# A change to a kernel

A Trainium2 kernel in Tile for eight cores. Each change is traced through the code before it is run; then its result is given, and at the end why.

## The inputs

From the reference program:

~~~python
kernel_name = 'mk_sandwich_d1_jaxref_r8_b0f2b5'
~~~

The reference program's inputs, by name, type and shape, before any split over the cores:

~~~text
L0_attn_x: bfloat16 [8, 256, 256]
L0_attn_Wq: bfloat16 [256, 256]
L0_attn_Wk: bfloat16 [256, 64]
L0_attn_Wv: bfloat16 [256, 64]
L0_attn_Wo: bfloat16 [256, 256]
L0_attn_b_out: bfloat16 [256]
L0_ffn_w_router: bfloat16 [8, 256]
L0_ffn_wg: bfloat16 [8, 640, 256]
L0_ffn_wu: bfloat16 [8, 640, 256]
L0_ffn_wd: bfloat16 [8, 256, 640]
L0_ffn_sg: bfloat16 [2, 640, 256]
L0_ffn_su: bfloat16 [2, 640, 256]
L0_ffn_sd: bfloat16 [2, 256, 640]
~~~

## The kernel

This version passes the check below.

~~~python
import numpy as np
import concourse.bass as bass
from concourse import mybir
F32 = mybir.dt.float32
BF = mybir.dt.bfloat16
H16 = mybir.dt.float16
ACT = mybir.ActivationFunctionType
ALU = mybir.AluOpType
AX = mybir.AxisListType
T, D, NH, NG, HD = 256, 256, 32, 8, 8
E, I = 8, 640
PMAX = 60000.0
FALLBACK = True
SCALE = 1.0 / np.sqrt(8.0)
NEG = -1.0e30
def input_shard_spec():
    return {"L0_attn_x": (("core_a", "core_b", "hbm"), None, None)}
def _consts():
    h = np.zeros((128, 1664), np.float32)
    h[:, 0:128] = np.eye(128)
    inv = 1.0 / 10000.0 ** (np.arange(0, HD, 2, dtype=np.float32) / HD)
    fr = np.outer(np.arange(T, dtype=np.float32), inv)
    p = np.arange(128)
    h[:, 128:128 + T] = np.cos(fr).T[p % 4]
    h[:, 128 + T:128 + 2 * T] = np.sin(fr).T[p % 4] * np.where(p % 8 < 4, -1.0, 1.0)[:, None]
    for k in range(4):
        h[:, 640 + 128 * k:768 + 128 * k] = ((p % 32) // 8 == k)[:, None]
        h[:, 1152 + 128 * k:1280 + 128 * k] = (p // 32 == k)[:, None]
    sel = np.zeros((128, 4, 128), np.float32)
    for j in range(4):
        for g in range(4):
            for d in range(8):
                sel[32 * g + 8 * j + d, j, 32 * g + d] = 1.0
    f = np.zeros((128, 142), np.float32)
    f[:, 0:128] = np.eye(128)
    for k in range(4):
        f[:, 128 + k] = (p % 32) // 8 == k
    f[:, 132] = p % 32 != 8
    f[:, 133] = -1.0 * (p % 32 == 8)
    for k in range(4):
        f[:, 134 + k] = p // 32 == k
    for tb in range(2):
        f[:, 138 + tb] = (p + 128 * tb) * 2.0 ** -7 + 2.0 ** -14
    b = np.zeros((128, 256), np.float32)
    b[:, 0:128] = np.where(p[None, :] > p[:, None], NEG, 0.0)
    b[:, 128:] = np.eye(128)
    return h, sel.reshape(128, 512), f, b
def kernel(tc, ins, outs):
    nc = tc.nc
    x_d = ins["L0_attn_x"]
    h_np, sel_np, f_np, b_np = _consts()
    import ml_dtypes
    ch_d = nc.inline_tensor(h_np.astype(np.float16), name="ch16")
    cs_d = nc.inline_tensor(sel_np.astype(np.float16), name="csel")
    cf_d = nc.inline_tensor(f_np, name="cf32")
    cb_d = nc.inline_tensor(b_np.astype(ml_dtypes.bfloat16), name="cbf")
    SYNC = mybir.DependencyInfo(mybir.DependencyClass.Sync, mybir.DependencyReason.DATA)
    with tc.sbuf_pool(name="w", bufs=1) as wp, tc.sbuf_pool(name="wk", bufs=3) as wk, \
            tc.psum_pool(name="ps", bufs=3) as ps:
        BUFS = {"s2": 3, "ms": 1, "pv": 1}
        def P(shape, dt, tag):
            return ps.tile(shape, dt, tag=tag, name=tag, bufs=BUFS[tag])
        def S2():
            return P([128, 2, 512], F32, "s2")
        MANUAL = {mybir.EngineType.PE, mybir.EngineType.Activation, mybir.EngineType.DVE, mybir.EngineType.Pool}
        msched = tc.manual_schedule(engines=MANUAL)
        msched.__enter__()
        wz = wp.tile([128, 512], H16, name="wz")
        nc.vector.memset(wz[:], 0.0)
        wbank = P([128, 512], F32, "pv")
        def warm(n):
            for _ in range(n):
                nc.tensor.matmul(wbank[:], lhsT=wz[:, 0:128], rhs=wz[:], start=True, stop=True, skip_group_check=True)
        x_sb = wp.tile([128, 2, D], BF, name="x_sb")
        wq = wp.tile([128, 2, 256], BF, name="wq")
        wkk = wp.tile([128, 2, 64], BF, name="wkk")
        wv = wp.tile([128, 2, 64], BF, name="wv")
        ch = wp.tile([128, 640], H16, name="ch")
        cm = wp.tile([128, 2, 4, 128], H16, name="cm")
        cf = wp.tile([128, f_np.shape[1]], F32, name="cf")
        cb = wp.tile([128, 256], BF, name="cb")
        cs = wp.tile([128, 4, 128], H16, name="cs")
        wo = wp.tile([128, 2, 256], BF, name="wo")
        bo = wp.tile([1, 256], BF, name="bo")
        wr = wp.tile([8, 256], BF, name="wr")
        nc.sync.dma_start(out=x_sb[:, 0, :], in_=x_d[0, 0:128])
        nc.scalar.dma_start(out=wkk[:], in_=ins["L0_attn_Wk"].rearrange("(k p) c -> p k c", p=128))
        nc.sync.dma_start(out=wq[:], in_=ins["L0_attn_Wq"].rearrange("(k p) c -> p k c", p=128))
        nc.scalar.dma_start(out=ch[:], in_=ch_d[:, 0:640])
        nc.sync.dma_start(out=x_sb[:, 1, :], in_=x_d[0, 128:256])
        nc.scalar.dma_start(out=cm[:].rearrange("p a j t -> p (a j t)"), in_=ch_d[:, 640:1664])
        nc.sync.dma_start(out=wv[:], in_=ins["L0_attn_Wv"].rearrange("(k p) c -> p k c", p=128))
        def late_loads():
            nc.gpsimd.dma_start(out=wo[:], in_=ins["L0_attn_Wo"].rearrange("(k p) c -> p k c", p=128))
            nc.gpsimd.dma_start(out=bo[:], in_=ins["L0_attn_b_out"].rearrange("(o c) -> o c", o=1))
            nc.gpsimd.dma_start(out=cf[:], in_=cf_d[:, :])
            nc.gpsimd.dma_start(out=cb[:], in_=cb_d[:, :])
            nc.gpsimd.dma_start(out=wr[:], in_=ins["L0_ffn_w_router"][:, :])
            nc.gpsimd.dma_start(out=cs[:].rearrange("p j m -> p (j m)"), in_=cs_d[:, :])
        identh = ch[:, 0:128]
        cosT = ch[:, 128:128 + T]
        sinT = ch[:, 128 + T:128 + 2 * T]
        ident32 = cf[:, 0:128]
        lo = cf[:, 138:140]
        maskb = cb[:, 0:128]
        identb = cb[:, 128:256]
        nc.scalar.preload_act_table(ACT.Exp)
        nhalf = wp.tile([128, 2], F32, name="nhalf")
        nc.gpsimd.memset(nhalf[:], -0.5)
        econ = wp.tile([128, 8], F32, name="econ")
        nc.gpsimd.memset(econ[:], float(np.exp(1.0)))
        va = wp.tile([128, 2, NG, 9], H16, name="va")
        nc.gpsimd.memset(va[:, :, :, 8:9], 1.0)
        ones = wp.tile([1, 128], BF, name="ones")
        nc.gpsimd.memset(ones[:], 1.0)
        onec = wp.tile([128, 1], BF, name="onec")
        nc.gpsimd.memset(onec[:], 1.0)
        rank = wp.tile([128, 8], F32, name="rank")
        for e in range(8):
            nc.gpsimd.memset(rank[:, e:e + 1], float(8 - e))
        warm(9)
        def ln_stats(src, name):
            mv = wk.tile([128, 2], F32, name=name + "mv")
            ve = wk.tile([128, 1], F32, name=name + "ve")
            rs = wk.tile([128, 1], F32, name=name + "rs")
            st = wk.tile([128, 6], F32, name=name + "st")
            first = nc.vector.bn_stats(out=st[:], in_=src)
            nc.vector.bn_aggr(out=mv[:], in_=st[:])
            nc.vector.tensor_scalar_add(out=ve[:], in0=mv[:, 1:2], scalar1=1e-5)
            nc.gpsimd.tensor_tensor(out=rs[:], in0=ve[:], in1=nhalf[:, 0:1], op=ALU.pow)
            return mv, rs, first
        wqk = wp.tile([128, 2, 2, 2, 256], BF, name="wqk")
        xnT = wp.tile([128, 2, T], H16, name="xnT")
        v1 = wq[:].rearrange("p k (h d) -> p k h d", d=8)
        kv = wkk[:].rearrange("p k (g d) -> p k g d", d=8)
        v2 = wqk[:, :, 1, 0, :].rearrange("p k (h d) -> p k h d", d=8)
        def ln1_apply(b, mv, rs):
            xn = wk.tile([128, D], H16, name="xn")
            nc.vector.tensor_scalar(out=xn[:], in0=x_sb[:, b, :], scalar1=mv[:, 0:1], scalar2=rs[:],
                                    op0=ALU.subtract, op1=ALU.mult)
            return xn
        def ln1_transpose(b, xn):
            tp = P([128, 2, 128], H16, "ms")
            for k in range(2):
                nc.tensor.transpose(tp[:, k, :], xn[:, 128 * k:128 * k + 128], identh)
            nc.scalar.copy(out=xnT[:, :, 128 * b:128 * b + 128], in_=tp[:])
        mv0, rs0, gate = ln_stats(x_sb[:, 0, :], "l1")
        for k in range(2):
            wka = wqk[:, k, 0, 1, :].rearrange("p (g j d) -> p g j d", g=8, j=4)
            wkr = wqk[:, k, 1, 1, :].rearrange("p (g j d) -> p g j d", g=8, j=4)
            nc.vector.tensor_copy(out=wka, in_=kv[:, k].unsqueeze(2).broadcast_to([128, 8, 4, 8]))
            nc.gpsimd.tensor_copy(out=wkr[:, :, :, 0:4], in_=kv[:, k, :, 4:8].unsqueeze(2).broadcast_to([128, 8, 4, 4]))
            nc.gpsimd.tensor_copy(out=wkr[:, :, :, 4:8], in_=kv[:, k, :, 0:4].unsqueeze(2).broadcast_to([128, 8, 4, 4]))
        nc.scalar.copy(out=v2[:, :, :, 0:4], in_=v1[:, :, :, 4:8])
        nc.scalar.copy(out=v2[:, :, :, 4:8], in_=v1[:, :, :, 0:4])
        xn0 = ln1_apply(0, mv0, rs0)
        ln1_transpose(0, xn0)
        warm(2)
        mv1, rs1, _ = ln_stats(x_sb[:, 1, :], "l1")
        xn1 = ln1_apply(1, mv1, rs1)
        late_loads()
        def tload(shape, name, src):
            t_ = wp.tile(shape, BF, name=name)
            i_ = nc.sync.dma_start_transpose(out=t_[:], in_=src)
            tc.add_manual_dep(i_.ins, gate.ins.name, SYNC, reason="weights after the first loads")
            return t_
        ffw = []
        for nm, e2 in [("s", 0)] + [("w", e) for e in range(4)]:
            g = tload([128, 2, 2 * I], f"{nm}g{e2}", ins[f"L0_ffn_{nm}g"][2 * e2:2 * e2 + 2].rearrange("e i h -> (e i) h"))
            u = tload([128, 2, 2 * I], f"{nm}u{e2}", ins[f"L0_ffn_{nm}u"][2 * e2:2 * e2 + 2].rearrange("e i h -> (e i) h"))
            d = tload([128, 5, 2 * D], f"{nm}d{e2}", ins[f"L0_ffn_{nm}d"][2 * e2:2 * e2 + 2].rearrange("e h i -> (e h) i"))
            ffw += [(g, u, d, 0), (g, u, d, 1)]
        qk = wp.tile([128, 2, 2, T], H16, name="qk")
        qbd = wp.tile([128, 2, 4, T], H16, name="qbd")
        kg = wp.tile([128, 2, 4, T], H16, name="kg")
        def project_pe(b):
            tsl = slice(128 * b, 128 * b + 128)
            pr = S2()
            prv = pr[:].rearrange("p a (q c t) -> p a q c t", q=2, c=2)
            for ar in (1, 0):
                for q in range(2):
                    for c in range(2):
                        for k in range(2):
                            w_ = wq[:, k, 128 * c:128 * c + 128] if (ar, q) == (0, 0) else wqk[:, k, ar, q, 128 * c:128 * c + 128]
                            nc.tensor.matmul(prv[:, ar, q, c, :], lhsT=w_, rhs=xnT[:, k, tsl], start=(k == 0), stop=(k == 1))
            return pr
        def rotary(b, pr):
            tsl = slice(128 * b, 128 * b + 128)
            r16 = wk.tile([128, 4, 128], H16, name="r16")
            nc.scalar.copy(out=r16[:], in_=pr[:, 1, :].rearrange("p (a t) -> p a t", a=4))
            t1 = wk.tile([128, 4, 128], H16, name="t1")
            nc.vector.tensor_tensor(out=t1[:], in0=pr[:, 0, :].rearrange("p (a t) -> p a t", a=4),
                                    in1=cosT[:, tsl].unsqueeze(1).broadcast_to([128, 4, 128]), op=ALU.mult)
            t2 = wk.tile([128, 4, 128], H16, name="t2")
            nc.vector.tensor_tensor(out=t2[:], in0=r16[:], in1=sinT[:, tsl].unsqueeze(1).broadcast_to([128, 4, 128]), op=ALU.mult)
            nc.vector.tensor_tensor(out=qk[:, :, :, tsl].rearrange("p q c t -> p (q c) t"), in0=t1[:], in1=t2[:], op=ALU.add)
            for hf in range(2):
                nc.vector.tensor_tensor(out=kg[:, hf, :, tsl], in0=qk[:, 1, hf, tsl].unsqueeze(1).broadcast_to([128, 4, 128]),
                                        in1=cm[:, 1], op=ALU.mult)
                nc.vector.tensor_tensor(out=qbd[:, hf, :, tsl], in0=qk[:, 0, hf, tsl].unsqueeze(1).broadcast_to([128, 4, 128]),
                                        in1=cm[:, 0], op=ALU.mult)
        def project_v(b):
            tsl = slice(128 * b, 128 * b + 128)
            v = P([128, 64], F32, "ms")
            for k in range(2):
                nc.tensor.matmul(v[:], lhsT=xnT[:, k, tsl], rhs=wv[:, k, :], start=(k == 0), stop=(k == 1))
            nc.scalar.copy(out=va[:, b, :, 0:8], in_=v[:].rearrange("p (g d) -> p g d", d=8))
        pr0 = project_pe(0)
        rotary(0, pr0)
        ln1_transpose(1, xn1)
        pr1 = project_pe(1)
        rotary(1, pr1)
        project_v(0)
        project_v(1)
        ctxT = wp.tile([128, 2, T], H16, name="ctxT")
        x1 = wp.tile([128, 2, D], F32, name="x1")
        xfT = wp.tile([128, 2, T], F32, name="xfT")
        xbT = wp.tile([128, 2, T], BF, name="xbT")
        every = wp.tile([128, 2, 8, D], BF, name="every")
        okt = wp.tile([128, 2, NH], BF, name="okt")
        comb = wp.tile([128, 2, 8], F32, name="comb")
        wrT = wp.tile([128, 2, 8], F32, name="wrT")
        acc = wp.tile([128, 2, D], F32, name="acc")
        res = wp.tile([128, 2, D], BF, name="res")
        jobs = [[(0, u // 4, u % 4, 0), (0, (u + 1) // 4, (u + 1) % 4, 0)] for u in range(0, 8, 2)]
        jobs += [[(1, u // 4, u % 4, 0), (1, u // 4, u % 4, 1)] for u in range(8)]
        pts, pvt = {}, {}
        def S(i):
            st = S2()
            for z, (tb, hf, gg, sb) in enumerate(jobs[i]):
                nc.tensor.matmul(st[:, z, :], lhsT=kg[:, hf, gg, 128 * sb:128 * sb + 128],
                                 rhs=qbd[:, hf, :, 128 * tb:128 * tb + 128], start=True, stop=True, skip_group_check=True)
            pt = wk.tile([128, 2, 512], H16, name="pt", bufs=6)
            nc.scalar.activation(out=pt[:], in_=st[:], func=ACT.Exp, scale=float(SCALE))
            z0 = 0 if tb == 0 else 1
            sel = pt[:, z0:2, :].rearrange("p z (j t) -> p (z j) t", j=4)
            nc.gpsimd.affine_select(out=sel, in_=sel, pattern=[[0, 4 * (2 - z0)], [1, 128]], compare_op=ALU.is_ge,
                                    fill=0.0, base=0, channel_multiplier=-1)
            pts[i] = pt
        def V(i):
            pt = pts[i]
            for z, (tb, hf, gg, sb) in enumerate(jobs[i]):
                if sb != tb:
                    continue
                if tb not in pvt:
                    pvt[tb] = P([128, NH, 9], F32, "pv")
                for j in range(4):
                    for s2 in range(tb + 1):
                        nc.tensor.matmul(pvt[tb][:, 16 * hf + 4 * gg + j, :], lhsT=pt[:, s2 if tb else z, 128 * j:128 * j + 128],
                                         rhs=va[:, s2, 4 * hf + gg, :], start=(s2 == 0), stop=(s2 == tb))
        def check(tb, pv):
            hi = wk.tile([128, NH], F32, name="hi")
            nc.vector.tensor_scalar(out=hi[:], in0=pv[:, :, 8], scalar1=PMAX, scalar2=None, op0=ALU.is_le)
            nc.vector.scalar_tensor_tensor(out=okt[:, tb, :], in0=pv[:, :, 8], scalar=lo[:, tb:tb + 1], in1=hi[:],
                                           op0=ALU.is_ge, op1=ALU.mult)
        def post(tb, pv):
            tsl = slice(128 * tb, 128 * tb + 128)
            rc = wk.tile([128, NH], F32, name="rc")
            nc.vector.reciprocal(out=rc[:], in_=pv[:, :, 8])
            ctx = wk.tile([128, NH, 8], H16, name="ctx")
            nc.vector.tensor_tensor(out=ctx[:], in0=pv[:, :, 0:8], in1=rc[:].unsqueeze(2).broadcast_to([128, NH, 8]), op=ALU.mult)
            check(tb, pv)
            yield
            cp = P([128, 2, 128], H16, "ms")
            for k in range(2):
                nc.tensor.transpose(cp[:, k, :], ctx[:].rearrange("p h d -> p (h d)")[:, 128 * k:128 * k + 128], identh)
            nc.vector.tensor_copy(out=ctxT[:, :, tsl], in_=cp[:])
            yield
            ao = P([128, D], F32, "ms")
            nc.tensor.matmul(ao[:], lhsT=ones[:], rhs=bo[:], start=True, stop=False)
            for k in range(2):
                nc.tensor.matmul(ao[:], lhsT=ctxT[:, k, tsl], rhs=wo[:, k, :], start=False, stop=(k == 1))
            mv, rs, _ = ln_stats(ao[:], "l2")
            yield
            an = wk.tile([128, D], F32, name="an")
            nc.vector.tensor_scalar(out=an[:], in0=ao[:], scalar1=mv[:, 0:1], scalar2=rs[:], op0=ALU.subtract, op1=ALU.mult)
            nc.vector.tensor_tensor(out=x1[:, tb, :], in0=an[:], in1=x_sb[:, tb, :], op=ALU.add)
            mv, rs, _ = ln_stats(x1[:, tb, :], "l3")
            yield
            xnf = wk.tile([128, D], F32, name="xnf")
            nc.vector.tensor_scalar(out=xnf[:], in0=x1[:, tb, :], scalar1=mv[:, 0:1], scalar2=rs[:],
                                    op0=ALU.subtract, op1=ALU.mult)
            yield
            xp = P([128, 2, 128], F32, "ms")
            for k in range(2):
                nc.tensor.transpose(xp[:, k, :], xnf[:, 128 * k:128 * k + 128], ident32)
            nc.vector.tensor_copy(out=xbT[:, :, tsl], in_=xp[:])
            nc.vector.tensor_copy(out=xfT[:, :, tsl], in_=xp[:])
            yield
            lg = P([128, 8], F32, "ms")
            for k in range(2):
                nc.tensor.matmul(lg[:], lhsT=xfT[:, k, tsl], rhs=wrT[:, k, :], start=(k == 0), stop=(k == 1))
            nl = wk.tile([128, 8], F32, name="nl")
            nc.vector.tensor_scalar_mul(out=nl[:], in0=lg[:], scalar1=-1.0)
            sc = wk.tile([128, 8], F32, name="sc")
            nc.gpsimd.tensor_tensor(out=sc[:], in0=econ[:], in1=nl[:], op=ALU.pow)
            yield
            nc.vector.tensor_scalar_add(out=sc[:], in0=sc[:], scalar1=1.0)
            nc.vector.reciprocal(out=sc[:], in_=sc[:])
            cur = sc
            sels = []
            for r in range(2):
                mx = wk.tile([128, 1], F32, name="mx")
                nc.vector.reduce_max(out=mx[:], in_=cur[:], axis=AX.X)
                eq = wk.tile([128, 8], F32, name="eq")
                nc.vector.scalar_tensor_tensor(out=eq[:], in0=cur[:], scalar=mx[:], in1=rank[:], op0=ALU.is_equal, op1=ALU.mult)
                k1 = wk.tile([128, 1], F32, name="k1")
                nc.vector.reduce_max(out=k1[:], in_=eq[:], axis=AX.X)
                oh = wk.tile([128, 8], F32, name="oh")
                nc.vector.tensor_scalar(out=oh[:], in0=eq[:], scalar1=k1[:], scalar2=None, op0=ALU.is_equal)
                sels.append((mx, oh))
                if r == 0:
                    cur = wk.tile([128, 8], F32, name="cur2")
                    nc.vector.scalar_tensor_tensor(out=cur[:], in0=oh[:], scalar=-4.0, in1=sc[:], op0=ALU.mult, op1=ALU.add)
                yield
            tot = wk.tile([128, 1], F32, name="tot")
            nc.vector.tensor_tensor(out=tot[:], in0=sels[0][0][:], in1=sels[1][0][:], op=ALU.add)
            nc.vector.reciprocal(out=tot[:], in_=tot[:])
            sel = wk.tile([128, 8], F32, name="sel")
            nc.vector.tensor_tensor(out=sel[:], in0=sels[0][1][:], in1=sels[1][1][:], op=ALU.add)
            nc.vector.scalar_tensor_tensor(out=comb[:, tb, :], in0=sel[:], scalar=tot[:], in1=sc[:], op0=ALU.mult, op1=ALU.mult)
            yield
        def step(g, n=1):
            for _ in range(n):
                next(g, None)
        def ffn(order, after):
            act = {}
            chunks = [(tb, 2 * p + q, c) for p, tb in order for q in range(2) for c in range(5)]
            pend = []
            seen = []
            def down(tb, n):
                if n == 0:
                    return
                ns = (0, 1) if n == 1 else (n,)
                y = P([128, D], F32, "ms" if len(seen) > 11 and len(seen) % 2 else "pv")
                seen.append(n)
                for m in ns:
                    _, _, dT, q = ffw[m]
                    for c in range(5):
                        nc.tensor.matmul(y[:], lhsT=act[tb, m, c], rhs=dT[:, c, D * q:D * q + D],
                                         start=(m == ns[0] and c == 0), stop=(m == n and c == 4))
                if n == 1:
                    nc.vector.tensor_copy(out=acc[:, tb, :], in_=y[:])
                else:
                    nc.vector.scalar_tensor_tensor(out=acc[:, tb, :], in0=y[:], scalar=comb[:, tb, n - 2:n - 1],
                                                   in1=acc[:, tb, :], op0=ALU.mult, op1=ALU.add)
                if (tb, n) in after:
                    after[tb, n]()
            for i in range(0, len(chunks), 4):
                gu = S2()
                grp = chunks[i:i + 4]
                for z, (tb, n, c) in enumerate(grp):
                    gT, uT, _, q = ffw[n]
                    for a, w in ((0, gT), (1, uT)):
                        for k in range(2):
                            nc.tensor.matmul(gu[:, a, 128 * z:128 * z + 128], lhsT=w[:, k, I * q + 128 * c:I * q + 128 * c + 128],
                                             rhs=xbT[:, k, 128 * tb:128 * tb + 128], start=(k == 0), stop=(k == 1))
                m = 128 * len(grp)
                s_ = wk.tile([128, 512], BF, name="silu")
                nc.scalar.activation(out=s_[:, 0:m], in_=gu[:, 0, 0:m], func=ACT.Silu)
                a_ = wk.tile([128, 512], BF, name="act", bufs=10)
                nc.vector.tensor_tensor(out=a_[:, 0:m], in0=s_[:, 0:m], in1=gu[:, 1, 0:m], op=ALU.mult)
                for z, key in enumerate(grp):
                    act[key] = a_[:, 128 * z:128 * z + 128]
                if pend:
                    down(*pend.pop(0))
                for tb, n, c in grp:
                    if c == 4:
                        pend.append((tb, n))
                yield
            for key in pend:
                down(*key)
        def final(tb):
            mv, rs, _ = ln_stats(acc[:, tb, :], "l4")
            fn = wk.tile([128, D], F32, name="fn")
            nc.vector.tensor_scalar(out=fn[:], in0=acc[:, tb, :], scalar1=mv[:, 0:1], scalar2=rs[:], op0=ALU.subtract, op1=ALU.mult)
            nc.vector.tensor_tensor(out=res[:, tb, :], in0=fn[:], in1=x1[:, tb, :], op=ALU.add)
            cc.remote_dma_broadcast_einops(every[:, tb], res[:, tb, :], remote_sem=cc.sems[tb], repeat="R p f -> S p R f")
            cc.wait_inc(cc.sems[tb], 16, acquire=[every[:, tb]])
            nc.sync.dma_start(out=outs[0].rearrange("r (b p) d -> b p r d", p=128)[tb], in_=every[:, tb])
        for i in range(4):
            S(i)
        wrp = P([128, 2, 8], BF, "ms")
        for k in range(2):
            nc.tensor.transpose(wrp[:, k, :], wr[:, 128 * k:128 * k + 128], identb[0:8, 0:8])
        nc.vector.tensor_copy(out=wrT[:], in_=wrp[:])
        V(0)
        S(4)
        V(1)
        S(5)
        V(2)
        S(6)
        V(3)
        p0 = post(0, pvt[0])
        step(p0)
        S(7)
        step(p0)
        V(4)
        S(8)
        step(p0)
        V(5)
        S(9)
        V(6)
        step(p0)
        S(10)
        V(7)
        S(11)
        V(8)
        V(9)
        step(p0)
        V(10)
        step(p0)
        V(11)
        check(1, pvt[1])
        okp = P([1, 2 * NH], F32, "ms")
        nc.tensor.matmul(okp[:], lhsT=onec[:], rhs=okt[:].rearrange("p a b -> p (a b)"), start=True, stop=True)
        oks = wp.tile([1, 1], F32, name="oks")
        nc.vector.reduce_sum(out=oks[:], in_=okp[:], axis=AX.X)
        bad = wp.tile([1, 1], mybir.dt.int32, name="bad")
        nc.vector.tensor_scalar(out=bad[:], in0=oks[:], scalar1=-1.0, scalar2=float(2 * NH * 128), op0=ALU.mult, op1=ALU.add)
        msched.__exit__(None, None, None)
        def safe_attention(tb, kaug, pv):
            tsl = slice(128 * tb, 128 * tb + 128)
            nj = 4 if tb == 0 else 2
            for hf in range(2):
                mt = wp.tile([128, 4, 128], BF, name=f"m{tb}{hf}")
                nc.gpsimd.memset(mt[:], 0.0)
                for gg in range(4):
                    rows = slice(32 * gg, 32 * gg + 32)
                    for j0 in range(0, 4, nj):
                        s_ = S2()[:, 0, :].rearrange("p (j s) -> p j s", j=nj)
                        nc.tensor.matmul(s_[:, :, 128 * tb:128 * tb + 128], lhsT=identb,
                                         rhs=maskb.unsqueeze(1).broadcast_to([128, nj, 128]),
                                         start=True, stop=True, skip_group_check=True)
                        for jj in range(nj):
                            nc.tensor.matmul(s_[:, jj, :], lhsT=qbd[rows, hf, j0 + jj, tsl], rhs=qk[rows, 1, hf, 0:512 // nj],
                                             start=False, stop=True, skip_group_check=True)
                        nc.vector.reduce_max(out=mt[:, j0:j0 + nj, 32 * gg + 8], in_=s_, axis=AX.X)
                rp = P([128, 4, 128], F32, "ms")
                for j in range(4):
                    nc.tensor.matmul(rp[:, j, :], lhsT=cs[:, j, :], rhs=qk[:, 0, hf, tsl], start=True, stop=False)
                    nc.tensor.matmul(rp[:, j, :], lhsT=mt[:, j, :], rhs=identb, start=False, stop=True)
                qa = wk.tile([128, 4, 128], H16, name="qa")
                nc.scalar.copy(out=qa[:], in_=rp[:])
                for gg in range(4):
                    rows = slice(32 * gg, 32 * gg + 32)
                    pts = []
                    for sb in range(tb + 1):
                        st = S2()
                        nc.tensor.matmul(st[:, 0, :], lhsT=kaug[rows, hf, 128 * sb:128 * sb + 128], rhs=qa[rows],
                                         start=True, stop=True)
                        pt = wk.tile([128, 4, 128], H16, name="spt", bufs=6)
                        nc.scalar.activation(out=pt[:], in_=st[:, 0, :].rearrange("p (j t) -> p j t", j=4), func=ACT.Exp, scale=float(SCALE))
                        if sb == tb:
                            nc.gpsimd.affine_select(out=pt[:], in_=pt[:], pattern=[[0, 4], [1, 128]], compare_op=ALU.is_ge,
                                                    fill=0.0, base=0, channel_multiplier=-1)
                        pts.append(pt)
                    for j in range(4):
                        h = 16 * hf + 4 * gg + j
                        for sb in range(tb + 1):
                            nc.tensor.matmul(pv[:, h, :], lhsT=pts[sb][:, j, :], rhs=va[:, sb, 4 * hf + gg, :],
                                             start=(sb == 0), stop=(sb == tb))
        if FALLBACK:
            unsafe = nc.values_load(bad[0:1, 0:1], min_val=0, max_val=2 * NH * 128)
            with tc.If(unsafe > 0, preferred_fallthrough_block=False, name="unsafe"):
                kaug = wp.tile([128, 2, T], H16, name="kaug")
                nc.vector.tensor_scalar(out=kaug[:], in0=qk[:, 1], scalar1=cf[:, 132:133], scalar2=cf[:, 133:134],
                                        op0=ALU.mult, op1=ALU.add)
                safe_attention(0, kaug, pvt[1])
                step(post(0, pvt[1]), 6)
                safe_attention(1, kaug, pvt[1])
        with tc.manual_schedule(engines=MANUAL):
            ORDER = [(0, 0), (1, 0), (2, 0), (0, 1), (1, 1), (2, 1), (3, 0), (4, 0), (3, 1), (4, 1)]
            AFTER = {(0, 9): lambda: final(0), (1, 9): lambda: final(1)}
            f = ffn(ORDER, AFTER)
            p1 = post(1, pvt[1])
            step(p1)
            step(f)
            step(p0)
            for i in range(14):
                step(p1)
                step(f)
                step(p0)
            coll = tc.collective(replica_groups=[list(range(8))], shared_outs=[every[:]], sems=2)
            cc = coll.__enter__()
            for _ in f:
                pass
            coll.__exit__(None, None, None)
~~~

## The check

Each version is built for the chip and then run in the instruction-level simulator with its race detector on. The run must end, and the outputs must be finite and agree with the reference within bounds. A version can fail by a data race, a semaphore race, a deadlock, NaN or inf, wrong values, a read of memory that it has not written, or a refusal by the build. The simulator fills memory that was never written with NaN and refuses most reads of bytes that still belong to an earlier tile. Tile gives a tile its slot at its first write; tiles of one tag take their slots in the order in which the code first writes them, while other ready work may be reordered; a deadlock over slots is found when the kernel is built.

## Change 1, to the kernel above

~~~diff
--- before.py
+++ after.py
@@ -65,6 +65,7 @@
         MANUAL = {mybir.EngineType.PE, mybir.EngineType.Activation, mybir.EngineType.DVE, mybir.EngineType.Pool}
         msched = tc.manual_schedule(engines=MANUAL)
         msched.__enter__()
+        res = wp.tile([128, 2, D + 2], BF, name="res")
         wz = wp.tile([128, 512], H16, name="wz")
         nc.vector.memset(wz[:], 0.0)
         wbank = P([128, 512], F32, "pv")
@@ -114,6 +115,7 @@
         ones = wp.tile([1, 128], BF, name="ones")
         nc.gpsimd.memset(ones[:], 1.0)
         onec = wp.tile([128, 1], BF, name="onec")
+        nc.gpsimd.memset(res[:, 0, D:D + 2], 0.0)
         nc.gpsimd.memset(onec[:], 1.0)
         rank = wp.tile([128, 8], F32, name="rank")
         for e in range(8):
@@ -216,12 +218,11 @@
         x1 = wp.tile([128, 2, D], F32, name="x1")
         xfT = wp.tile([128, 2, T], F32, name="xfT")
         xbT = wp.tile([128, 2, T], BF, name="xbT")
-        every = wp.tile([128, 2, 8, D], BF, name="every")
+        every = wp.tile([128, 2, 8, D + 2], BF, name="every")
         okt = wp.tile([128, 2, NH], BF, name="okt")
         comb = wp.tile([128, 2, 8], F32, name="comb")
         wrT = wp.tile([128, 2, 8], F32, name="wrT")
         acc = wp.tile([128, 2, D], F32, name="acc")
-        res = wp.tile([128, 2, D], BF, name="res")
         jobs = [[(0, u // 4, u % 4, 0), (0, (u + 1) // 4, (u + 1) % 4, 0)] for u in range(0, 8, 2)]
         jobs += [[(1, u // 4, u % 4, 0), (1, u // 4, u % 4, 1)] for u in range(8)]
         pts, pvt = {}, {}
@@ -323,7 +324,8 @@
         def step(g, n=1):
             for _ in range(n):
                 next(g, None)
-        def ffn(order, after):
+        ORDER = [(0, 0), (1, 0), (2, 0), (0, 1), (1, 1), (2, 1), (3, 0), (4, 0), (3, 1), (4, 1)]
+        def ffn(order):
             act = {}
             chunks = [(tb, 2 * p + q, c) for p, tb in order for q in range(2) for c in range(5)]
             pend = []
@@ -344,8 +346,8 @@
                 else:
                     nc.vector.scalar_tensor_tensor(out=acc[:, tb, :], in0=y[:], scalar=comb[:, tb, n - 2:n - 1],
                                                    in1=acc[:, tb, :], op0=ALU.mult, op1=ALU.add)
-                if (tb, n) in after:
-                    after[tb, n]()
+                if n == 9:
+                    final[0](tb)
             for i in range(0, len(chunks), 4):
                 gu = S2()
                 grp = chunks[i:i + 4]
@@ -370,55 +372,76 @@
                 yield
             for key in pend:
                 down(*key)
-        def final(tb):
-            mv, rs, _ = ln_stats(acc[:, tb, :], "l4")
-            fn = wk.tile([128, D], F32, name="fn")
-            nc.vector.tensor_scalar(out=fn[:], in0=acc[:, tb, :], scalar1=mv[:, 0:1], scalar2=rs[:], op0=ALU.subtract, op1=ALU.mult)
-            nc.vector.tensor_tensor(out=res[:, tb, :], in0=fn[:], in1=x1[:, tb, :], op=ALU.add)
-            cc.remote_dma_broadcast_einops(every[:, tb], res[:, tb, :], remote_sem=cc.sems[tb], repeat="R p f -> S p R f")
-            cc.wait_inc(cc.sems[tb], 16, acquire=[every[:, tb]])
-            nc.sync.dma_start(out=outs[0].rearrange("r (b p) d -> b p r d", p=128)[tb], in_=every[:, tb])
+        final = [None]
+        def exchange(every, res, f):
+            with tc.collective(replica_groups=[list(range(8))], shared_outs=[every[:]], sems=2) as cc:
+                def fin(tb):
+                    mv, rs, _ = ln_stats(acc[:, tb, :], "l4")
+                    fn = wk.tile([128, D], F32, name="fn")
+                    nc.vector.tensor_scalar(out=fn[:], in0=acc[:, tb, :], scalar1=mv[:, 0:1], scalar2=rs[:],
+                                            op0=ALU.subtract, op1=ALU.mult)
+                    nc.vector.tensor_tensor(out=res[:, tb, 0:D], in0=fn[:], in1=x1[:, tb, :], op=ALU.add)
+                    cc.remote_dma_broadcast_einops(every[:, tb], res[:, tb, :], remote_sem=cc.sems[tb], repeat="R p f -> S p R f")
+                    cc.wait_inc(cc.sems[tb], 16, acquire=[every[:, tb]])
+                    nc.sync.dma_start(out=outs[0].rearrange("r (b p) d -> b p r d", p=128)[tb], in_=every[:, tb, :, 0:D])
+                final[0] = fin
+                for _ in f:
+                    pass
         for i in range(4):
             S(i)
         wrp = P([128, 2, 8], BF, "ms")
         for k in range(2):
             nc.tensor.transpose(wrp[:, k, :], wr[:, 128 * k:128 * k + 128], identb[0:8, 0:8])
         nc.vector.tensor_copy(out=wrT[:], in_=wrp[:])
+        S(4)
         V(0)
-        S(4)
+        S(5)
         V(1)
-        S(5)
+        S(6)
         V(2)
-        S(6)
+        S(7)
         V(3)
         p0 = post(0, pvt[0])
         step(p0)
-        S(7)
+        S(8)
         step(p0)
         V(4)
-        S(8)
+        S(9)
         step(p0)
         V(5)
-        S(9)
+        S(10)
         V(6)
         step(p0)
-        S(10)
+        S(11)
         V(7)
-        S(11)
+        step(p0)
         V(8)
         V(9)
-        step(p0)
         V(10)
         step(p0)
+        f = ffn(ORDER)
+        step(f)
         V(11)
-        check(1, pvt[1])
-        okp = P([1, 2 * NH], F32, "ms")
-        nc.tensor.matmul(okp[:], lhsT=onec[:], rhs=okt[:].rearrange("p a b -> p (a b)"), start=True, stop=True)
-        oks = wp.tile([1, 1], F32, name="oks")
-        nc.vector.reduce_sum(out=oks[:], in_=okp[:], axis=AX.X)
+        p1 = post(1, pvt[1])
+        step(p1)
+        step(f)
+        step(p0)
+        for i in range(14):
+            step(p1)
+            step(f)
+            step(p0)
+        okf = wp.tile([128, 1], F32, name="okf")
+        nc.vector.reduce_sum(out=okf[:], in_=okt[:].rearrange("p a b -> p (a b)"), axis=AX.X)
+        nc.vector.tensor_scalar(out=res[:, 1, D:D + 2], in0=okf[:].broadcast_to([128, 2]), scalar1=float(2 * NH), scalar2=None,
+                                op0=ALU.not_equal)
+        exchange(every, res, f)
+        msched.__exit__(None, None, None)
+        anyb = wp.tile([128, 1], BF, name="anyb")
+        nc.vector.reduce_max(out=anyb[:], in_=every[:, 1, :, D], axis=AX.X)
+        okp = P([1, 1], F32, "ms")
+        nc.tensor.matmul(okp[:], lhsT=anyb[:], rhs=onec[:], start=True, stop=True)
         bad = wp.tile([1, 1], mybir.dt.int32, name="bad")
-        nc.vector.tensor_scalar(out=bad[:], in0=oks[:], scalar1=-1.0, scalar2=float(2 * NH * 128), op0=ALU.mult, op1=ALU.add)
-        msched.__exit__(None, None, None)
+        nc.vector.tensor_copy(out=bad[:], in_=okp[:])
         def safe_attention(tb, kaug, pv):
             tsl = slice(128 * tb, 128 * tb + 128)
             nj = 4 if tb == 0 else 2
@@ -461,28 +484,17 @@
                             nc.tensor.matmul(pv[:, h, :], lhsT=pts[sb][:, j, :], rhs=va[:, sb, 4 * hf + gg, :],
                                              start=(sb == 0), stop=(sb == tb))
         if FALLBACK:
-            unsafe = nc.values_load(bad[0:1, 0:1], min_val=0, max_val=2 * NH * 128)
+            unsafe = nc.values_load(bad[0:1, 0:1], min_val=0, max_val=128)
             with tc.If(unsafe > 0, preferred_fallthrough_block=False, name="unsafe"):
                 kaug = wp.tile([128, 2, T], H16, name="kaug")
                 nc.vector.tensor_scalar(out=kaug[:], in0=qk[:, 1], scalar1=cf[:, 132:133], scalar2=cf[:, 133:134],
                                         op0=ALU.mult, op1=ALU.add)
-                safe_attention(0, kaug, pvt[1])
-                step(post(0, pvt[1]), 6)
-                safe_attention(1, kaug, pvt[1])
-        with tc.manual_schedule(engines=MANUAL):
-            ORDER = [(0, 0), (1, 0), (2, 0), (0, 1), (1, 1), (2, 1), (3, 0), (4, 0), (3, 1), (4, 1)]
-            AFTER = {(0, 9): lambda: final(0), (1, 9): lambda: final(1)}
-            f = ffn(ORDER, AFTER)
-            p1 = post(1, pvt[1])
-            step(p1)
-            step(f)
-            step(p0)
-            for i in range(14):
-                step(p1)
-                step(f)
-                step(p0)
-            coll = tc.collective(replica_groups=[list(range(8))], shared_outs=[every[:]], sems=2)
-            cc = coll.__enter__()
-            for _ in f:
-                pass
-            coll.__exit__(None, None, None)
+                for tb in range(2):
+                    pv = P([128, NH, 9], F32, "pv")
+                    safe_attention(tb, kaug, pv)
+                    for _ in post(tb, pv):
+                        pass
+                res2 = wp.tile([128, 2, D + 2], BF, name="res2")
+                nc.vector.memset(res2[:, :, D:D + 2], 0.0)
+                every2 = wp.tile([128, 2, 8, D + 2], BF, name="every2")
+                exchange(every2, res2, ffn(ORDER))
~~~

### Trace

1. Hunks in order.
- `res` becomes `[128, 2, D + 2]` BF and is declared first. A Pool memset fills `res[:, 0, D:D+2]`.
- `every` becomes `[128, 2, 8, D + 2]`, and the old `res` goes.
- `ORDER` moves up and `ffn` loses `after`. `if n == 9: final[0](tb)` replaces the callback.
- `final(tb)` becomes `exchange(every, res, f)` with its own collective and 2 sems.
- The S/V calls shift by one. The `step(p0)` calls move, and `f = ffn(ORDER)` with one `step(f)` comes before `V(11)`.
- The `p1`/`f`/`p0` loop, a new `okf` flag and `exchange` come before `msched.__exit__`.
- `bad` now comes from `every[:, 1, :, D]`.
- The `If` body redoes attention, post, ffn and exchange with `res2` and `every2`.

2. Padding: who writes the extra columns of `res` before the remote send? `res[:, 0, D:D+2]` comes from the Pool memset. `res[:, 1, D:D+2]` comes from the `not_equal` tensor_scalar, written ahead of `exchange`. `fin(tb)` fills `0:D` before its broadcast. All 258 columns of each half have a writer under the name `res`, so this closes.

3. Sizes: `every` grows from 2·8·256·2 = 8192 to 8256 bytes per partition, and `res` from 1024 to 1032. `every2` and `res2` add about 9.3 KB. Besides the FFN weights (15 tiles, 5 groups of 5120 + 5120 + 5120 bytes = 76,800 bytes), the resident tiles are of a few KB each. The total stays under the roughly 208 KiB the Trainium skill gives as usable on its SBUF page.

4. S/V order: does `V(i)` ever precede `S(i)`? S(0)–S(3) and S(4) come before V(0), and each later S leads by more than before. S(11) comes before V(7). Live `pt` tiles number at most six: after S(5), tiles 1–5 remain live once V(0) is done. After S(8), V(3) is done, so 4–8 are live. After S(11), V(6) is done, so 7–11 are live. `bufs=6` holds.

5. Tag `pv`, one slot: `wbank`, `pvt[0]`, `pvt[1]`, then the `y` tiles. `pvt[0]` is last read in `post` segment 1 (`rc`, `ctx`, `check`), run by the first `step(p0)` before V(4), the first writer of `pvt[1]`. `pvt[1]` is last read in the first `step(p1)`, and the first `y` comes later. The slot order is consistent.

6. Segments of `post`, one per `next`: 1 `rc`/`ctx`/`check`; 2 `cp`; 3 `ao`; 4 `an`/`x1`; 5 `xnf`; 6 `xp` with `xbT`; 7 `lg`/`sc`; 8 round r=0; 9 round r=1; 10 `tot` and the write `out=comb[:, tb, :]`.

7. Count of `step(p0)` in the new text: after V(3) 1; after S(8) 2; after S(9) 3; after V(6) 4; after V(7) 5; after V(10) 6. The first `step(f)` follows. It reads `xbT[:, k, 0:128]`, written in segment 6. That read closes with nothing to spare.

8. Count onward. After V(11): p1 segment 1, f step 2, p0 segment 7. Loop i=0: p1 2, f 3, p0 8. i=1: p1 3, f 4, p0 9. i=2: p1 4, f 5, p0 10. Within a trip the order is `step(p1)`, `step(f)`, `step(p0)`, so f step 5 is emitted before p0 segment 10.

9. Contents of f steps, four chunks each, with five chunks per expert and `pend` popped before the push:
- step 1, chunks 0–3: nothing pending.
- step 2, chunks 4–7: pushes (0,0).
- step 3, chunks 8–11: pops (0,0), which returns at `if n == 0`; pushes (0,1) from chunk 9.
- step 4, chunks 12–15: pops (0,1), writes `acc[:, 0, :]` by tensor_copy; pushes (0,2) from chunk 14.
- step 5, chunks 16–19: pops (0,2) and emits `scalar_tensor_tensor(... scalar=comb[:, tb, n - 2:n - 1] ...)`, that is `comb[:, 0, 0:1]`.

10. Does anything write `comb[:, 0, 0:1]` before f step 5? The only writer of `comb` is segment 10 of `post`. For tb=0 that runs at the end of trip i=2, after f step 5 of the same trip. For tb=1 it runs in p1 segment 10, at i=8, into another half. No memset touches `comb`. The read is emitted first and the write second.

11. Cross-check with the earlier version: there f step 1 came after `step(p1)` in the tail, so in trip i the f step is 2+i and f step 5 falls at i=3, one trip after p0 segment 10 at i=2. The early `step(f)` before V(11) moved f one ahead while p0 had still made six steps. That takes away the only trip of lead, and the disagreement with the passing code is explained.

12. Could ordering repair it? Both instructions are on VectorE, an engine in `MANUAL`, so they keep the written order. Dependencies follow the traced order: the later write waits on the earlier read, not the reverse. Nothing can bring the write forward. Also, `comb` takes its slot at its first write, which comes after this read, so the operand names a tile with no contents yet.

13. The other half: `comb[:, 1, 0:1]` is read for (1,2). Its c==4 chunk is index 44, in f step 12, popped no earlier than step 13 at i=10. p1 segment 10 runs at i=8, so that half is in order. `xbT` for tb=1 is first used by chunk 30 in f step 8 at i=5; p1 segment 6 ran at i=4. Fine.

14. Remaining: `final[0]` is called only for n == 9, whose chunks end well past the 16 steps taken before `exchange` sets it: (0,9) ends at chunk 79, in group 19. The `If` condition comes from flags of all eight cores after `wait_inc` with `acquire`, so every core takes the same branch. `bad` reads row 1's column D of each sender, which step 2 covers. No fault shows there.

15. Weighing: one fault is met on every schedule, the read of `comb[:, 0, 0:1]` ahead of its only writer. It could also surface as NaN in `acc`, since unwritten memory holds NaN, but the first thing wrong is a read of memory never written. The forecast is a failure by that read.

Verdict before the run: it reads memory that it has not written, or goes out of bounds (chance of passing: 4 in 100).

### Result

The version read memory that it had not written, or went out of bounds.

~~~text
concourse.bass_interp.WorkerFailure: Worker process crashed during simulation: 1 (exit code 1), 2 (exit code 1), 3 (exit code 1), 4 (exit code 1), 5 (exit code 1), 6 (exit code 1), 7 (exit code 1), 8 (exit code 1)
Worker 1 raised RuntimeError: Attempt to read data for sbuf tensor comb_307 (id: 68) accessed memory that's uninitialized
(The other workers' errors are in this exception's `raised`, and on stderr.)
~~~

## Trying a fix

Steps 8 to 10 found it: the comb_307 that worker 1 reports uninitialized is `comb`, and its half 0 is read in trip i=2 before `p0` writes it. The repair must put that write first; swapping two calls in the loop does so and keeps the early `step(f)`.

~~~diff
--- before.py
+++ after.py
@@ -429,6 +429,6 @@
         for i in range(14):
             step(p1)
+            step(p0)
             step(f)
-            step(p0)
         okf = wp.tile([128, 1], F32, name="okf")
         nc.vector.reduce_sum(out=okf[:], in_=okt[:].rearrange("p a b -> p (a b)"), axis=AX.X)
~~~

In trip i=2 `p0` now reaches segment 10 before f step 5 reads `comb[:, 0, 0:1]`; half 1 keeps its order, i=8 against i=10. The swap changes no tile count or space. In the loop `p0` takes no `ms` tile, so the one slot is not newly contested. The open risk is what the early stop hid: the two collectives, the one in the `If` arm above all, and the repeated output store. Passing is likely. Chance of passing: 82 in 100.

The patched version passed the check.

The run confirms that the swap removes the uninitialised read and that nothing behind it fails the check; the patched version was not run on a chip. It does not show whether the `If` arm was entered. The patch cures the fault and keeps the early `step(f)`. Only trips i=0 to 2 change, since `p0` then ends; i=0 and i=1 did not need it. By the count, a further `step(p0)` before the loop would also put the write first; that was not run.

## Why change 1 failed

The rule that decides comes from the code: the manual schedule keeps VectorE in written order, and a later write cannot serve an earlier read. Before the change, one trip of lead protected the line that reads `comb`. On a chip the result would be wrong too, unless the `If` arm is taken and computes it again: the Trainium skill calls VectorE's queue strict FIFO, so leftover SBUF bytes would weight the term (not run).

The trace in hindsight. Steps 7 to 10 decided it and hold. Step 11 rightly explained why the earlier order passed, and step 15 rightly chose an uninitialised read over NaN. Steps 13 and 14 blamed nothing further, and the patched version passes with the lines they cover unchanged, apart from the place of `step(f)` after `step(p0)` in each trip.

To carry over. When generators are interleaved by hand and one is advanced by an extra step, recount per trip which step first reads a tile, and which step of the other generator first writes it.
